# A change to a kernel

A Trainium2 kernel in raw Bass. Each change is traced through the code before it is run; then its result is given, and at the end why.

## The inputs

From the reference program:

~~~python
kernel_name = 'mk_flamingo_gated_d2_seqx_r8_d25e2c'
~~~

The reference program's inputs, by name, type and shape:

~~~text
x: float32 [8, 128, 256]
ctx_2048: float32 [8, 128, 256]
g_xattn: float32 [2]
g_ffn: float32 [2]
L0_xattn_ssm_kernel: float32 [16, 256]
L0_xattn_D: float32 [16]
L0_ffn_w_gate: float32 [256, 64]
L0_ffn_w_shared_up: float32 [256, 128]
L0_ffn_w_shared_down: float32 [64, 256]
L0_ffn_w_up: float32 [64, 256, 64]
L0_ffn_w_down: float32 [64, 32, 256]
L1_xattn_time_decay: float32 [256]
L1_xattn_time_first: float32 [256]
L1_ffn_gate_weight: float32 [8, 256]
L1_ffn_w_gate: float32 [8, 176, 256]
L1_ffn_w_up: float32 [8, 176, 256]
L1_ffn_w_down: float32 [8, 256, 176]
L1_ffn_w_shared_gate: float32 [352, 256]
L1_ffn_w_shared_up: float32 [352, 256]
L1_ffn_w_shared_down: float32 [256, 352]
~~~

## The kernel

This version passes the check below. Parts that the changes do not touch are left out, as marked.

~~~python
from contextlib import ExitStack
import concourse.bass as bass
from concourse import mybir
F32 = mybir.dt.float32
F32R = mybir.dt.float32r
BF16 = mybir.dt.bfloat16
U32 = mybir.dt.uint32
I32 = mybir.dt.int32
ALU = mybir.AluOpType
ACT = mybir.ActivationFunctionType
AX = mybir.AxisListType
P = 128
B, R, C = 8, 128, 256
NT = C // P
HEADS, HD = 16, 8
HG = 4
NHG = HEADS // HG
HB = B // 2
KW = HD * HD
BLK = NT * HG
LN_EPS = 1e-5
KT = 3
CP = KT * P
# ... lines 24 to 26 left out
WD0 = [min(CE0, ES0 - a) * H0 for a in range(0, ES0, CE0)]
CH0 = len(WD0)
UW0 = 2 * sum(WD0)
NK0 = sum(-(-w // P) for w in WD0)
E1, H1, TOP1, HS1 = 8, 176, 2, 352
ES1 = E1 + HS1 // H1
CF1 = CP // ES1
WD1 = [ES1 * min(CF1, H1 - a) for a in range(0, H1, CF1)]
CH1 = len(WD1)
UW1 = 2 * sum(WD1)
NK1 = sum(-(-w // P) for w in WD1)
Q1 = CH0 * B
L0 = 4
W0 = NT * UW0 + NK0 * C
NP0 = 16
PC0 = W0 // NP0
NPZ, NPL = 1, 6
GR1 = 4
NU1 = GR1 * B
PCU1 = NT * UW1 // NU1
ND1 = NK1
DPR = 3 * KT
D1_OVER = -(-DPR * C // (2 * CP))
DP0 = ND1 - KT - 2
DOWNS0 = [list(range(a, b)) for a, b in ((0, 0), (0, 0), (0, 3), (3, 5), (5, 7), (7, DP0))]
Z0_POOL = (0, 1, 2, 3)
LAG = 3
Q_END = Q1 + CH1 * B
DOWNS1 = [list(range(DP0 + a, DP0 + b)) for a, b in ((0, 1), (1, 3), (3, ND1 - DP0), (0, 0), (0, 0))]
PIECES0 = (1, 2, 4, 5)
SPLITS0 = (0, 1, 3, 4)
RT0, RT1 = 11, 11
EK, EV, WK = 4, 2, 8
Y0 = 4
S_GATE, S_TD, S_FS = 0, 4, 4 + NT
S_WG0 = S_FS + NT
S_WG1 = S_WG0 + NT * E0
SMALL = S_WG1 + NT * E1
def build(nc, small_d, x, ctx_t, ctx_rev, conv_pad, w0, w1, taps_d, out):
    es = ExitStack()
    with es:
        def sb(name, shape, dt=F32, stack=es):
            return stack.enter_context(nc.sbuf_tensor(name, shape, dt))
        def pb(name, shape):
            return es.enter_context(nc.psum_tensor(name, shape, F32))
        def sem(name):
            return es.enter_context(nc.semaphore(name))
# ... lines 74 to 79 left out
        xs = sb("xs", [P, B, C])
# ... lines 81 to 84 left out
        w0_lo = sb("w0_lo", [P, W0], F32R)
# ... lines 86 to 96 left out
        bst = sb("bst", [P, 6])
        mv = sb("mv", [P, 2])
        ve = sb("ve", [P, 1])
# ... lines 100 to 108 left out
        tz = sb("tz", [P, 2, HG, 2 * P], stack=a_stage)
        z = sb("z", [P, NT, HG, B * KW], stack=a_stage)
        qt = sb("qt", [P, NT, B, R], stack=a_stage)
        prod = sb("prod", [P, 4, B * KW], stack=a_stage)
        oc = sb("oc", [P, NT, B, R], stack=a_stage)
# ... lines 114 to 156 left out
        U = [pb(f"U{i}", [P, 2, 512]) for i in range(2)]
        HT = [pb(f"HT{i}", [P, 512]) for i in range(2)]
        DN = pb("DN", [P, 512])
        M0 = pb("M0", [P, 512])
        Y = [U[0][:, 0, :], U[0][:, 1, :], U[1][:, 0, :], U[1][:, 1, :]]
        M = [M0, HT[0], HT[1], DN] + Y
        TURN, LG, PS = M0[:, 0:C], M0[:, C:C + E0], M0[:, C + E0:C + 2 * E0]
        g1 = g[:, :, E0 - E1:E0 - E1 + ES1]
        LG1 = M0[:, C:C + E1]
        def up0(low, t, a, b):
            return (w0_hi, w0_lo)[low][:, t * UW0 + a:t * UW0 + b]
        def up1(low, t, a, b):
            return (w1u_hi, w1u_lo)[low][:, t * UW1 + a:t * UW1 + b]
        def down0(low, k):
            return (w0_hi, w0_lo)[low][:, NT * UW0 + k * C:NT * UW0 + (k + 1) * C]
        def down1_at(k):
            return (k // DPR) * UW0 + (k % DPR) * C
        def down1(low, k):
            return (w0_hi, w0_lo)[low][:, down1_at(k):down1_at(k) + C]
        ctx_in = [sem(f"ctx_in{i}") for i in range(NT)]
        x_in = [sem(f"x_in{i}") for i in range(2)]
        small_in, ct_in, out_done = sem("small_in"), sem("ct_in"), sem("out_done")
        toep0_in, toep_in = sem("toep0_in"), sem("toep_in")
        w0_in = [sem(f"w0_in{i}") for i in range(L0)]
        w1_in = [sem(f"w1_in{i}") for i in range(L0)]
        down1_in = [sem(f"down1_in{j}") for j in range(CH1)]
        pad_in, with_d, taps_out = sem("pad_in"), sem("with_d"), sem("taps_out")
        memset_ok, const_ok, iota_ok = sem("memset_ok"), sem("const_ok"), sem("iota_ok")
        passed_dve, passed_pool = sem("passed_dve"), sem("passed_pool")
        setup_dve, setup_act = sem("setup_dve"), sem("setup_act")
        s0_hi, s0_lo = sem("s0_hi"), sem("s0_lo")
        s1_hi, s1_lo = sem("s1_hi"), sem("s1_lo")
        qstep, qvar_ok, qrstd_ok, qn_ok = sem("qstep"), sem("qvar_ok"), sem("qrstd_ok"), sem("qn_ok")
        qT_ps, qT_ok = sem("qT_ps"), sem("qT_ok")
        z_dve, z_pool, z0_pool = sem("z_dve"), sem("z_pool"), sem("z0_pool")
        conv_ps, oc_ok = sem("conv_ps"), sem("oc_ok")
        prod_ok = sem("prod_ok")
        oT_ps, x1_ok = sem("oT_ps"), sem("x1_ok")
        ln_step, var_ok, rstd_ok, xn_ok = sem("ln_step"), sem("var_ok"), sem("rstd_ok"), sem("xn_ok")
        xT_ps, xT_ok, xT_hi_ok, xT_lo_ok = sem("xT_ps"), sem("xT_ok"), sem("xT_hi_ok"), sem("xT_lo_ok")
        lg_ps, nmx_ok, exp_ok, route, mask_ok = sem("lg_ps"), sem("nmx_ok"), sem("exp_ok"), sem("route"), sem("mask_ok")
        pos_ps, g_ok, run_ok = sem("pos_ps"), sem("g_ok"), sem("run_ok")
        up_ps, sil_ok, av_ok, hw_ok = sem("up_ps"), sem("sil_ok"), sem("av_ok"), sem("hw_ok")
        hT_ps, hT_hi_ok, hT_lo_ok, down_ps = sem("hT_ps"), sem("hT_hi_ok"), sem("hT_lo_ok"), sem("down_ps")
        x2_ok, x4_ok, pad_ok, hpad_ok = sem("x2_ok"), sem("x4_ok"), sem("pad_ok"), sem("hpad_ok")
        ln2_step, var2_ok, rstd2_ok, xn2_ok = sem("ln2_step"), sem("var2_ok"), sem("rstd2_ok"), sem("xn2_ok")
        kT_ps, ek_ok, ev_ok, wk = sem("kT_ps"), sem("ek_ok"), sem("ev_ok"), sem("wk")
        y_ok, yT_ps, x3_ok = sem("y_ok"), sem("yT_ps"), sem("x3_ok")
        block = es.enter_context(nc.Block())
        def tiles(width):
            return -(-width // P)
        def width0(j, last=False):
            return WD0[j] if j < CH0 else (WD1 if last else WD0)[j - CH0]
        def width1(j):
            return WD1[j % CH1]
        def pieces0(columns):
            return -(-columns // PC0)
        def z_dve_count(hg, h):
            own = [i for i in range(HG) if i not in Z0_POOL]
            return HG + len(own) * (hg - 1) + own.index(h) + 1 if hg else h + 1
        def dyn(t, b):
            if isinstance(b, int):
                return t[:, b]
            return t[:, bass.ds(b, 1)].rearrange("p o c -> p (o c)")
        def ctx_of(b):
            if isinstance(b, int):
                return ct[:, :, b, :]
            return ct[:, :, bass.ds(b, 1), :].rearrange("p t o r -> p t (o r)")
        @block.sync
        def _(sp):
            def toeplitz(hg, signal):
                src = bass.AP(taps_d.tensor, hg * (HG * 3 * P), [[1, P], [3 * P, HG], [1, 2 * P]])
                sp.dma_start(tz[:, hg % 2], src).then_inc(signal, 16)
            sp.dma_start(padded[:], conv_pad).then_inc(pad_in, 16)
            sp.dma_start(cr[:, 0], ctx_rev[:, 0]).then_inc(ctx_in[0], 16)
            sp.wait_ge(with_d, 1)
            sp.dma_start(taps_d, padded[:, 0:3 * P]).then_inc(taps_out, 16)
            for i in range(2):
                half = slice(i * HB, (i + 1) * HB)
                sp.dma_start(xs[:, half], x[half].rearrange("b r c -> r b c")).then_inc(x_in[i], 16)
            sp.wait_ge(taps_out, 16)
            toeplitz(0, toep0_in)
            sp.dma_start(small[:], small_d).then_inc(small_in, 16)
            sp.dma_start(cr[:, 1], ctx_rev[:, 1]).then_inc(ctx_in[1], 16)
            toeplitz(1, toep_in)
            for i in range(L0):
                part = slice(i * W0 // L0, (i + 1) * W0 // L0)
                sp.dma_start(w0_raw[:, part], w0[:, part]).then_inc(w0_in[i], 16)
            for hg in range(2, NHG):
                sp.wait_ge(toep_in, 16 * (hg - 1))
                sp.wait_ge(conv_ps, BLK * (hg - 1))
                toeplitz(hg, toep_in)
            sp.wait_ge(x1_ok, B)
            for i in range(L0):
                part = slice(i * NT * UW1 // L0, (i + 1) * NT * UW1 // L0)
                sp.dma_start(w1_raw[:, part], w1[:, part]).then_inc(w1_in[i], 16)
                if i == 0:
                    sp.dma_start(ct[:], ctx_t).then_inc(ct_in, 16)
            sp.wait_ge(up_ps, CH0 * (B - 1) + D1_OVER)
            for j in range(CH1):
                at, src, n = down1_at(KT * j), NT * UW1 + KT * j * C, tiles(WD1[j]) * C
                sp.dma_start(w0_raw[:, at:at + n], w1[:, src:src + n])\
                    .then_inc(down1_in[j], 16)
            with sp.Fori(0, B) as b:
                sp.wait_ge(x4_ok, b + 1)
                sp.dma_start(out[bass.ds(b, 1)].rearrange("b r c -> r (b c)"), dyn(xs, b)).then_inc(out_done, 16)
            sp.wait_ge(out_done, 16 * B)
        @block.gpsimd
        def _(pool):
# ... lines 266 to 275 left out
            pool.wait_ge(const_ok, 4)
            def z_of(t, hg, h, signal):
                rows = cr[:, t, :, bass.ds(hg * (HG * HD) + h * HD, HD)]
                pool.tensor_tensor(z[:, t, h, :].rearrange("p (b i j) -> p b i j", b=B, i=HD),
                                   rows.unsqueeze(3).to_broadcast([P, B, HD, HD]),
                                   rows.unsqueeze(2).to_broadcast([P, B, HD, HD]), ALU.mult).then_inc(signal, 1)
            def low0(m):
                pool.wait_ge(s0_hi, m + 1)
                at = bass.ds(m * PC0, PC0)
                pool.tensor_tensor(w0_lo[:, at], w0_raw[:, at], w0_hi[:, at].bitcast(F32),
                                   ALU.subtract).then_inc(s0_lo, 1)
            for i in range(2):
                half = slice(i * HB, (i + 1) * HB)
                pool.wait_ge(qvar_ok, i + 1)
                pool.tensor_tensor(rsq[:, half], veq[:, half], nhalf[:, half], ALU.pow).then_inc(qrstd_ok, 1)
            pool.wait_ge(ctx_in[1], 16)
            for h in range(HG):
                z_of(1, 0, h, z_pool)
            pool.wait_ge(ctx_in[0], 16)
            with pool.Fori(0, NHG - 1) as hg:
                for h in range(HG):
                    pool.wait_ge(conv_ps, BLK * hg + NT * (h + 1))
                    z_of(1, hg + 1, h, z_pool)
                    if h in Z0_POOL:
                        z_of(0, hg + 1, h, z0_pool)
                    if h < NPZ:
                        low0(NPZ * hg + h)
            for m in range(NPZ * (NHG - 1), NP0 - NPL):
                low0(m)
            def rstd(n):
                pool.wait_ge(var_ok, n + 1)
                pool.tensor_tensor(rs[:], ve[:], nhalf[:, 0:1], ALU.pow).then_inc(rstd_ok, 1)
            def rstd2(b):
                pool.wait_ge(var2_ok, b + 1)
                pool.tensor_tensor(rs2[:], ve2[:], nhalf[:, 0:1], ALU.pow).then_inc(rstd2_ok, 1)
            def xT_low(n, par):
                pool.wait_ge(xT_hi_ok, n + 1)
                pool.tensor_tensor(xT_lo[:, par], xT[:], xT_hi[:, par].bitcast(F32), ALU.subtract)\
                    .then_inc(xT_lo_ok, 1)
            def weigh(q, par, weights, experts, width):
                pool.wait_ge(av_ok, q + 1)
                if not (isinstance(q, int) and q < 2):
                    pool.wait_ge(hT_ps, q - 1)
                pool.tensor_tensor(hw[:, par, 0:width].rearrange("p (e h) -> p e h", e=experts),
                                   av[:, 0:width].rearrange("p (e h) -> p e h", e=experts),
                                   weights.unsqueeze(2).to_broadcast([P, experts, width // experts]), ALU.mult)\
                    .then_inc(hw_ok, 1)
            def weigh0(q, c, par):
                experts = WD0[c] // H0
                weigh(q, c % 2, g[:, par, c * CE0:c * CE0 + experts], experts, WD0[c])
            def weigh1(q, c, par):
                weigh(q, (CH1 * par + c) % 2, g1[:, par, :], ES1, WD1[c])
            def low_up1(m):
                pool.wait_ge(s1_hi, m + 1)
                at = bass.ds(m * PCU1, PCU1)
                pool.tensor_tensor(w1u_lo[:, at], w1_raw[:, at], w1u_hi[:, at].bitcast(F32),
                                   ALU.subtract).then_inc(s1_lo, 1)
            def with_values(b):
                pool.wait_ge(ct_in, 16)
                pool.wait_ge(ek_ok, EK * b + EK)
                pool.tensor_tensor(ev[:], ek[:], ctx_of(b), ALU.mult).then_inc(ev_ok, 1)
                pool.tensor_tensor(own_v[:], own_k[:], ctx_of(b), ALU.mult).then_inc(ev_ok, 1)
            def divided(b):
                pool.wait_ge(kT_ps, b + 1)
                pool.sem_inc(passed_pool, 1)
                pool.tensor_copy(yt[:, :, 0:1], ctx_of(b)[:, :, 0:1]).then_inc(y_ok, 1)
                pool.wait_ge(wk, WK * b + WK)
                pool.tensor_tensor(yt[:, :, 1:R], own_v[:, :, 1:R], ek[:, :, 1:R], ALU.mult).then_inc(y_ok, 1)
            def low_down1(k):
                pool.wait_ge(s1_hi, NU1 + k + 1)
                at = down1_at(k)
                pool.tensor_tensor(w0_lo[:, at:at + C], w0_raw[:, at:at + C], w0_hi[:, at:at + C].bitcast(F32),
                                   ALU.subtract).then_inc(s1_lo, 1)
            def step0(b, par, first, last):
                q = CH0 * b + LAG
                for k in range(CH0):
                    c, tile_par = (k + LAG) % CH0, par if k < CH0 - LAG else 1 - par
                    if k == 0:
                        if not first:
                            rstd2(b - 1)
                        rstd(b + 1)
                    if k == 1:
                        xT_low(b + 1, 1 - par)
                    if k == 2 and first:
                        low0(NP0 - 1)
                    if k == CH0 - LAG:
                        pool.wait_ge(g_ok, b + 2)
                    if k == 4 and not first:
                        divided(b - 1)
                    (weigh1 if last and c < LAG else weigh0)(q + k, c, tile_par)
                    if k == 2 and not first:
                        with_values(b - 1)
                    if last:
                        for m in DOWNS0[k]:
                            low_down1(m)
                    elif first and k > 1:
                        for m in (2 * k - 4, 2 * k - 3):
                            low_up1(m)
                    elif not first and k in PIECES0:
                        low_up1(GR1 * b + (GR1 + PIECES0.index(k)))
            rstd(0)
            low0(NP0 - NPL)
            xT_low(0, 0)
            low0(NP0 - NPL + 1)
            low0(NP0 - NPL + 2)
            pool.wait_ge(g_ok, 1)
            for c in range(LAG):
                weigh0(c, c, 0)
                if c < LAG - 1:
                    low0(NP0 - LAG + c)
            step0(0, 0, True, False)
            with pool.Fori(0, (B - 2) // 2) as i:
                for k in range(2):
                    step0(2 * i + (k + 1), 1 - k, False, False)
            step0(B - 1, 1, False, True)
            def step1(b, par, first, last):
                q = CH1 * b + (Q1 + LAG)
                for k in range(CH1 if not last else CH1 - LAG):
                    if k == 0:
                        if first:
                            rstd2(B - 1)
                        if not last:
# ... lines 398 to 402 left out
                    if k == 4 and first:
                        divided(B - 1)
                    weigh1(q + k, (k + LAG) % CH1, par if k < CH1 - LAG else 1 - par)
                    if first:
                        for m in DOWNS1[k]:
                            low_down1(m)
                    if k == 1 and first:
                        with_values(B - 1)
            step1(0, 0, True, False)
            with pool.Fori(0, (B - 2) // 2) as i:
                for k in range(2):
# ... lines 414 to 416 left out
        def _(act):
# ... lines 418 to 432 left out
            def turned(n, par):
                act.wait_ge(xT_ps, n + 1)
                act.activation(xT[:].rearrange("p t r -> p (t r)"), TURN, ACT.Copy).then_inc(xT_ok, 1)
                act.activation(xT_hi[:, par].rearrange("p t r -> p (t r)"), TURN, ACT.Copy).then_inc(xT_hi_ok, 1)
            def exp0(b):
                act.wait_ge(lg_ps, b + 1)
                act.activation(es0[:], LG, ACT.Exp, scale=-1.0).then_inc(exp_ok, 1)
            def exp1(b):
                act.wait_ge(nmx_ok, b + 1)
                act.activation(es0[:, 0:E1], LG1, ACT.Exp, bias=nmx[:, 0:1]).then_inc(exp_ok, 1)
            def ek_of(b):
                act.wait_ge(kT_ps, b + 1)
                act.wait_ge(setup_dve, 4)
                for dst, bias in ((ek, nmax), (own_k, umin)):
                    for t in range(NT):
                        act.activation(dst[:, t, :], TURN[:, t * R:(t + 1) * R], ACT.Exp, bias=bias[:, t:t + 1])\
                            .then_inc(ek_ok, 1)
            def silu(q, par, width):
                act.wait_ge(up_ps, q + 1)
                if not (isinstance(q, int) and q == 0):
                    act.wait_ge(av_ok, q)
                act.activation(sil[:, 0:width], U[par][:, 0, 0:width], ACT.Silu).then_inc(sil_ok, 1)
            def high(q, par, width):
                act.wait_ge(hT_ps, q + 1)
                if not (isinstance(q, int) and q < 2):
                    act.wait_ge(down_ps, q - 1)
                n = tiles(width) * P
                act.activation(hT_hi[:, par, 0:n], HT[par][:, 0:n], ACT.Copy).then_inc(hT_hi_ok, 1)
            def split_up1(m):
                at = bass.ds(m * PCU1, PCU1)
                act.activation(w1u_hi[:, at], w1_raw[:, at], ACT.Copy).then_inc(s1_hi, 1)
            def split_down1(k):
                if k % KT == 0:
                    act.wait_ge(down1_in[k // KT], 16)
                at = down1_at(k)
                act.activation(w0_hi[:, at:at + C], w0_raw[:, at:at + C], ACT.Copy).then_inc(s1_hi, 1)
            def step0(b, par, first, last):
                q = CH0 * b + LAG
                for k in range(CH0):
                    silu(q + k, (k + LAG) % 2, width0(k + LAG, last))
                    if k == 1:
                        turned(b + 1, 1 - par)
                    high(q + (k - 2), (k + LAG) % 2, width0(k + 1, last))
                    if last:
                        for m in DOWNS0[k]:
                            split_down1(m)
                    elif first and k > 1:
                        if k == 2:
                            act.wait_ge(w1_in[0], 16)
                        for m in (2 * k - 4, 2 * k - 3):
                            split_up1(m)
                    elif not first and k in SPLITS0:
                        split_up1(GR1 * b + (GR1 + SPLITS0.index(k)))
                    if k == 1:
                        if last:
                            exp1(0)
                        else:
                            exp0(b + 1)
                        if not first:
                            ek_of(b - 1)
# ... lines 493 to 504 left out
            def step1(b, par, first, last):
# ... lines 506 to 520 left out
                if last:
                    high(Q_END - 2, (Q_END - 2) % 2, WD1[CH1 - 2])
                    high(Q_END - 1, (Q_END - 1) % 2, WD1[CH1 - 1])
            step1(0, 0, True, False)
            with act.Fori(0, (B - 2) // 2) as i:
                for k in range(2):
                    step1(2 * i + (k + 1), 1 - k, False, False)
            step1(B - 1, 1, False, True)
        @block.tensor
        def _(pe):
            def turn(dst, src):
                return pe.transpose(dst, src, ident[:])
            pe.wait_ge(const_ok, 4)
            def q_turn(b):
                pe.wait_ge(qn_ok, b + 1)
                if b >= 4:
                    pe.wait_ge(qT_ok, b - 3)
                for t in range(NT):
                    mm = turn(M[b % 4][:, t * P:(t + 1) * P], qn[:, b, t * P:(t + 1) * P])
                mm.then_inc(qT_ps, 1)
            def conv(hg, h, t):
                k = NT * h + t
                tap, bank = tz[:, hg % 2, h], Y[k % Y0]
                if t == 0:
                    if h == 0:
                        if hg == 0:
                            pe.wait_ge(toep0_in, 16)
                        else:
                            pe.wait_ge(toep_in, 16 * hg)
                    if hg > 0 and h in Z0_POOL:
                        pe.wait_ge(z0_pool, len(Z0_POOL) * (hg - 1) + Z0_POOL.index(h) + 1)
                    else:
                        pe.wait_ge(z_dve, z_dve_count(hg, h))
                pe.wait_ge(prod_ok, BLK * hg + k + 1)
                if t == 0:
                    mm = pe.matmul(bank, tap[:, 0:P], z[:, 0, h, :], start=True, stop=True)
                else:
                    pe.matmul(bank, tap[:, P:2 * P], z[:, 0, h, :], start=True, stop=False)
                    pe.wait_ge(z_pool, HG * hg + h + 1)
                    mm = pe.matmul(bank, tap[:, 0:P], z[:, 1, h, :], start=False, stop=True)
                mm.then_inc(conv_ps, 1)
            conv(0, 0, 0)
            for b in range(B):
                q_turn(b)
            conv(0, 0, 1)
            for hg in range(NHG):
                for h in range(1 if hg == 0 else 0, HG):
                    for t in range(NT):
                        conv(hg, h, t)
            pe.wait_ge(oc_ok, BLK * NHG)
            for b in range(B):
                for t in range(NT):
                    mm = turn(M[b][:, t * P:(t + 1) * P], oc[:, t, b, :])
                mm.then_inc(oT_ps, 1)
            def pre(n):
                pe.wait_ge(xn_ok, n + 1)
                for t in range(NT):
                    mm = turn(TURN[:, t * P:(t + 1) * P], xn[:, t * P:(t + 1) * P])
                mm.then_inc(xT_ps, 1)
            def logits(n, w, dst):
                pe.wait_ge(xT_hi_ok, n + 1)
                if not (isinstance(n, int) and n == 0):
                    pe.wait_ge(exp_ok, n)
                for t in range(NT):
                    mm = pe.matmul(dst, xT[:, t, :], w[:, t, :], start=(t == 0), stop=(t == NT - 1))
                mm.then_inc(lg_ps, 1)
            def places(b):
                pe.wait_ge(mask_ok, b + 1)
                pe.wait_ge(run_ok, b + 1)
                pe.matmul(PS, tri[:], maskb[:], start=True, stop=False)
                pe.matmul(PS, ones[:], run[:], start=False, stop=True).then_inc(pos_ps, 1)
            def up(q, n, xpar, c, upar, w, widths):
                width = widths[c]
                if not (isinstance(q, int) and q < 2):
                    pe.wait_ge(av_ok, q - 1)
                if isinstance(q, int) and q < 2:
                    pe.wait_ge(x1_ok, B - 2 + 2 * q)
                if isinstance(q, int) and q < CH0:
                    pe.wait_ge(s0_lo, pieces0((NT - 1) * UW0 + 2 * (c * CP + width)))
# ... lines 600 to 602 left out
                for i, (xp, t, low) in enumerate(parts):
                    if c == 0 and i == 2 * NT:
                        pe.wait_ge(xT_lo_ok, n + 1)
                    for half in range(2):
                        a = 2 * c * widths[0] + half * width
                        mm = pe.matmul(U[upar][:, half, 0:width], xp[:, xpar, t, :], w(low, t, a, a + width),
                                       start=(i == 0), stop=(i == len(parts) - 1))
                mm.then_inc(up_ps, 1)
            def turn_h(q, par, width):
                pe.wait_ge(hw_ok, q + 1)
                if not (isinstance(q, int) and q < 2):
                    pe.wait_ge(hT_lo_ok, q - 1)
                for k in range(tiles(width)):
                    mm = turn(HT[par][:, k * P:(k + 1) * P], hw[:, par, k * P:(k + 1) * P])
                mm.then_inc(hT_ps, 1)
            def down(q, par, c, widths, w, free=None):
                n, chunks = tiles(widths[c]), len(widths)
                if isinstance(q, int) and q < CH0:
# ... lines 621 to 625 left out
                for i, (h, k, low) in enumerate(parts):
                    if i == 2 * n:
                        pe.wait_ge(hT_lo_ok, q + 1)
                    mm = pe.matmul(DN[:, 0:C], h[:, par, k * P:(k + 1) * P], w(low, c * KT + k),
                                   start=(c == 0 and i == 0), stop=(c == chunks - 1 and i == len(parts) - 1))
                mm.then_inc(down_ps, 1)
            def kT(b):
                pe.wait_ge(xn2_ok, b + 1)
                pe.wait_ge(xT_hi_ok, b + 3)
                for t in range(NT):
                    mm = turn(TURN[:, t * P:(t + 1) * P], xn2[:, t * P:(t + 1) * P])
                mm.then_inc(kT_ps, 1)
            def yT(b):
                pe.wait_ge(y_ok, 2 * b + 2)
                for t in range(NT):
                    mm = turn(TURN[:, t * P:(t + 1) * P], yt[:, t, :])
                mm.then_inc(yT_ps, 1)
            def step0(b, par, first, last):
                q = CH0 * b + LAG
                for k in range(CH0):
                    c = (k + LAG) % CH0
                    if k < CH0 - LAG:
                        up(q + k, b, par, c, c % 2, up0, WD0)
                    elif last:
                        if c == 0:
                            pe.wait_ge(s1_lo, NU1)
                        up(q + k, b + 1, 1 - par, c, c % 2, up1, WD1)
                    else:
                        up(q + k, b + 1, 1 - par, c, c % 2, up0, WD0)
                    turn_h(q + (k - 2), c % 2, width0(k + 1, last))
                    if k == 1:
                        pre(b + 1)
                    down(q + (k - LAG), (c + 1) % 2, k, WD0, down0, (x2_ok, b) if k == 0 and not first else None)
                    if k == 1:
                        if not first:
                            kT(b - 1)
                        logits(b + 1, wg1 if last else wg0, LG1 if last else LG)
                    if k == CH0 - LAG and not last:
                        places(b + 1)
                if not first:
                    yT(b - 1)
# ... lines 667 to 709 left out
        def _(dve):
            def after(ins, s, value):
                ins.then_inc(s, 1)
                dve.wait_ge(s, value)
                dve.sem_inc(passed_dve, 1)
# ... lines 715 to 719 left out
            dve.sem_inc(prod_ok, Y0)
            def z_of(hg, h):
                rows = cr[:, 0, :, bass.ds(hg * (HG * HD) + h * HD, HD)]
                dve.tensor_tensor(z[:, 0, h, :].rearrange("p (b i j) -> p b i j", b=B, i=HD),
                                  rows.unsqueeze(3).to_broadcast([P, B, HD, HD]),
                                  rows.unsqueeze(2).to_broadcast([P, B, HD, HD]), ALU.mult).then_inc(z_dve, 1)
            dve.wait_ge(ctx_in[0], 16)
            for h in range(HG):
                z_of(0, h)
            for i in range(2):
                half = range(i * HB, (i + 1) * HB)
                dve.wait_ge(x_in[i], 16)
                for b in half:
                    dve.bn_stats(bstq[:, b, :], xs[:, b, :]).then_inc(qstep, 1)
                dve.wait_ge(qstep, (2 * i + 1) * HB)
                dve.sem_inc(passed_dve, 1)
                for b in half:
                    dve.bn_aggr(mvq[:, b, :], bstq[:, b, :]).then_inc(qstep, 1)
                dve.wait_ge(qstep, (2 * i + 2) * HB)
                dve.tensor_scalar(veq[:, i * HB:(i + 1) * HB], mvq[:, i * HB:(i + 1) * HB, 1], LN_EPS, None,
                                  ALU.add).then_inc(qvar_ok, 1)
            for b in range(B):
                if b % HB == 0:
                    dve.wait_ge(qrstd_ok, b // HB + 1)
                dve.tensor_scalar(qn[:, b, :], xs[:, b, :], mvq[:, b, 0:1], rsq[:, b:b + 1],
                                  ALU.subtract, ALU.mult).then_inc(qn_ok, 1)
            dve.wait_ge(small_in, 16)
            dve.tensor_scalar(nmax[:], fs, 0.0, -1.0, ALU.max, ALU.mult).then_inc(setup_dve, 1)
            dve.tensor_scalar(umin[:], fs, 0.0, None, ALU.min).then_inc(setup_dve, 1)
            dve.tensor_scalar(tdc[:], td, 80.0, None, ALU.min).then_inc(setup_dve, 1)
            dve.wait_ge(qT_ok, B)
            def sum_rows(hg, k):
                h, t = k // NT, k % NT
                dve.wait_ge(prod_ok, BLK * hg + (k + 1 + Y0))
                dve.tensor_reduce(oc[:, t, :, bass.ds(hg * (HG * HD) + h * HD, HD)],
                                  prod[:, k % 4, :].rearrange("p (b i j) -> p b j i", b=B, i=HD),
                                  AX.X, ALU.add).then_inc(oc_ok, 1)
            def step(hg, last):
                for k in range(BLK):
                    h, t = k // NT, k % NT
                    dve.wait_ge(conv_ps, BLK * hg + (k + 1))
                    if k >= 4:
                        dve.wait_ge(oc_ok, BLK * hg + (k - 3))
                    q = qt[:, t, :, bass.ds(hg * (HG * HD) + h * HD, HD)]
                    dve.tensor_tensor(prod[:, k % 4, :].rearrange("p (b i j) -> p b i j", b=B, i=HD),
                                      Y[k % Y0].rearrange("p (b i j) -> p b i j", b=B, i=HD),
                                      q.unsqueeze(3).to_broadcast([P, B, HD, HD]), ALU.mult)\
                        .then_inc(prod_ok, 1)
                    if t == NT - 1 and not last and h not in Z0_POOL:
                        z_of(hg + 1, h)
                    if k > 0:
                        sum_rows(hg, k - 1)
                sum_rows(hg, BLK - 1)
                dve.wait_ge(oc_ok, BLK * (hg + 1))
            with dve.Fori(0, NHG - 1) as hg:
                step(hg, False)
            step(NHG - 1, True)
            def tile_of(b):
                return dyn(xs, b)
            def stats(n, b, ready, count):
                dve.wait_ge(ready, count)
                dve.sem_inc(passed_dve, 1)
                after(dve.bn_stats(bst[:], tile_of(b)), ln_step, 2 * n + 1)
                after(dve.bn_aggr(mv[:], bst[:]), ln_step, 2 * n + 2)
                dve.tensor_scalar(ve[:], mv[:, 1:2], LN_EPS, None, ALU.add).then_inc(var_ok, 1)
            def normed(n, b):
                if not (isinstance(n, int) and n == 0):
                    dve.wait_ge(xT_ps, n)
                dve.wait_ge(rstd_ok, n + 1)
                dve.tensor_scalar(xn[:], tile_of(b), mv[:, 0:1], rs[:, 0:1], ALU.subtract, ALU.mult)\
                    .then_inc(xn_ok, 1)
            def add_conv(b):
                dve.wait_ge(oT_ps, b + 1)
                dve.scalar_tensor_tensor(out=xs[:, b, :], in0=M[b][:, 0:C], scalar=gt[:, 0:1],
                                         in1=xs[:, b, :], op0=ALU.mult, op1=ALU.add).then_inc(x1_ok, 1)
            dve.wait_ge(setup_act, 3)
            add_conv(0)
            stats(0, 0, x1_ok, 1)
            add_conv(1)
            add_conv(2)
            normed(0, 0)
            for b in range(3, B):
                add_conv(b)
            dve.memset(run[:], 0.0).then_inc(run_ok, 1)
            dve.memset(sa[:, :, 0:1], 0.0).then_inc(pad_ok, 1)
            dve.memset(sb_[:, :, 0:1], 1.0).then_inc(pad_ok, 1)
            dve.memset(g[:, :, E0:ES0], 1.0).then_inc(pad_ok, 1)
            dve.wait_ge(pad_ok, 3)
            def best(top, experts, at):
                after(dve.max(v8[:], sc[:, 0:experts]), route, at + 1)
                after(dve.max_index(i8[:], v8[:], sc[:, 0:experts]), route, at + 2)
                after(dve.tensor_copy(f8[:], i8[:]), route, at + 3)
                dve.tensor_tensor(eq[:, 0:top, 0:experts],
                                  iota0[:, 0:experts].unsqueeze(1).to_broadcast([P, top, experts]),
                                  f8[:, 0:top].unsqueeze(2).to_broadcast([P, top, experts]),
                                  ALU.is_equal).then_inc(route, 1)
            def chosen(top, experts, at):
                dve.wait_ge(route, at + 4)
                after(dve.tensor_reduce(mask[:, 0:experts], eq[:, 0:top, 0:experts].rearrange("p k e -> p e k"),
                                        AX.X, ALU.add), route, at + 5)
            def route0(b):
                at = RT0 * b
                dve.wait_ge(exp_ok, b + 1)
                after(dve.tensor_scalar(sc[:], es0[:], 1.0, None, ALU.add), route, at + 1)
                after(dve.reciprocal(sc[:], sc[:]), route, at + 2)
                best(TOP0, E0, at + 2)
            def chosen0(b):
                chosen(TOP0, E0, RT0 * b + 2)
                dve.tensor_copy(maskb[:], mask[:]).then_inc(mask_ok, 1)
            def scores0(b):
                at = RT0 * b + 7
                dve.tensor_tensor(msc[:], mask[:], sc[:], ALU.mult).then_inc(route, 1)
                dve.tensor_reduce(den[:], v8[:, 0:TOP0], AX.X, ALU.add).then_inc(route, 1)
                dve.wait_ge(route, at + 2)
                dve.reciprocal(rden[:], den[:]).then_inc(route, 1)
            def weights0(b, par):
                at = RT0 * b + 10
                dve.wait_ge(pos_ps, b + 1)
                if not (isinstance(b, int) and b == 0):
                    dve.wait_ge(hw_ok, CH0 * b - CH0 + 1)
                dve.wait_ge(route, at)
                after(dve.scalar_tensor_tensor(out=g[:, par, 0:E0], in0=PS, scalar=float(CAP0), in1=msc[:],
                                               op0=ALU.is_lt, op1=ALU.mult), route, at + 1)
                dve.tensor_scalar(g[:, par, 0:E0], g[:, par, 0:E0], rden[:, 0:1], None, ALU.mult).then_inc(g_ok, 1)
                dve.tensor_tensor(run[:], run[:], maskb[:], ALU.add).then_inc(run_ok, 1)
            def logit_max(b):
                dve.wait_ge(lg_ps, b + (B + 1))
                dve.tensor_reduce(nmx[:], LG1, AX.X, ALU.max, negate=True).then_inc(nmx_ok, 1)
            def route1(b):
                at = RT1 * b + RT0 * B
                dve.wait_ge(exp_ok, b + (B + 1))
                after(dve.tensor_reduce(den[:], es0[:, 0:E1], AX.X, ALU.add), route, at + 1)
                after(dve.reciprocal(rden[:], den[:]), route, at + 2)
                after(dve.tensor_scalar(sc[:, 0:E1], es0[:, 0:E1], rden[:, 0:1], None, ALU.mult), route, at + 3)
                best(TOP1, E1, at + 3)
            def weights1(b, par):
                at = RT1 * b + RT0 * B
                chosen(TOP1, E1, at + 3)
                dve.tensor_tensor(msc[:, 0:E1], mask[:, 0:E1], sc[:, 0:E1], ALU.mult).then_inc(route, 1)
                dve.tensor_reduce(den[:], v8[:, 0:TOP1], AX.X, ALU.add).then_inc(route, 1)
                dve.wait_ge(route, at + 10)
                after(dve.reciprocal(rden[:], den[:]), route, at + 11)
                dve.tensor_scalar(g1[:, par, 0:E1], msc[:, 0:E1], rden[:, 0:1], None, ALU.mult).then_inc(g_ok, 1)
            def act_of(q, par, width):
                dve.wait_ge(sil_ok, q + 1)
                if not (isinstance(q, int) and q == 0):
                    dve.wait_ge(hw_ok, q)
                dve.tensor_tensor(av[:, 0:width], sil[:, 0:width], U[par][:, 1, 0:width], ALU.mult).then_inc(av_ok, 1)
            def low(q, par, width):
                dve.wait_ge(hT_hi_ok, q + 1)
                n = tiles(width) * P
                dve.tensor_tensor(hT_lo[:, par, 0:n], HT[par][:, 0:n], hT_hi[:, par, 0:n].bitcast(F32),
                                  ALU.subtract).then_inc(hT_lo_ok, 1)
            def add(q, b, gate, done):
                dve.wait_ge(down_ps, q)
                dve.scalar_tensor_tensor(out=tile_of(b), in0=DN[:, 0:C], scalar=gt[:, gate:gate + 1],
                                         in1=tile_of(b), op0=ALU.mult, op1=ALU.add).then_inc(done, 1)
            def stats2(b):
                dve.wait_ge(x2_ok, b + 1)
                dve.sem_inc(passed_dve, 1)
                after(dve.bn_stats(bst2[:], tile_of(b)), ln2_step, 2 * b + 1)
            def variance2(b):
                after(dve.bn_aggr(mv2[:], bst2[:]), ln2_step, 2 * b + 2)
                dve.tensor_scalar(ve2[:], mv2[:, 1:2], LN_EPS, None, ALU.add).then_inc(var2_ok, 1)
            def normed2(b):
                dve.wait_ge(rstd2_ok, b + 1)
                dve.tensor_scalar(xn2[:], tile_of(b), mv2[:, 0:1], rs2[:, 0:1], ALU.subtract, ALU.mult)\
                    .then_inc(xn2_ok, 1)
            def scan(b, dst, src, ready):
                dve.wait_ge(*ready)
                for t in range(NT):
                    dve.tensor_tensor_scan(dst[:, t, 1:R + 1], dc[:, t:t + 1].to_broadcast([P, R]),
                                           src[:, t, :], 0.0, ALU.mult, ALU.add).then_inc(wk, 1)
            def denominator(b):
                dve.wait_ge(wk, WK * b + 2)
                dve.wait_ge(ev_ok, EV * b + 1)
                dve.tensor_tensor(ek[:], own_k[:], sb_[:, :, 0:R], ALU.add).then_inc(wk, 1)
            def numerator(b):
                dve.wait_ge(wk, WK * b + 6)
                dve.wait_ge(ev_ok, EV * b + EV)
                dve.tensor_tensor(own_v[:], own_v[:], sa[:, :, 0:R], ALU.add).then_inc(wk, 1)
            def inverse(b, t):
                dve.wait_ge(wk, WK * b + 3)
                dve.reciprocal(ek[:, t, :], ek[:, t, :]).then_inc(wk, 1)
            def add_y(b):
                dve.wait_ge(yT_ps, b + 1)
                dve.scalar_tensor_tensor(out=tile_of(b), in0=TURN, scalar=gt[:, 1:2],
                                         in1=tile_of(b), op0=ALU.mult, op1=ALU.add).then_inc(x3_ok, 1)
            def step0(b, par, first, last):
                q = CH0 * b + LAG
                def act(k):
                    act_of(q + k, (k + LAG) % 2, width0(k + LAG, last))
                def low_of(k):
                    low(q + (k - 2), (k + LAG) % 2, width0(k + 1, last))
                if not first:
                    stats2(b - 1)
                    variance2(b - 1)
                if last:
                    stats(B, 0, x3_ok, 1)
                else:
                    stats(b + 1, b + 1, x1_ok, B)
                act(0)
                if not first:
                    normed2(b - 1)
                normed(b + 1, 0 if last else b + 1)
                low_of(0)
                act(1)
                low_of(1)
                if last:
                    logit_max(0)
                    route1(0)
                else:
                    route0(b + 1)
                act(2)
                low_of(2)
                if last:
                    weights1(0, 1 - par)
                else:
                    chosen0(b + 1)
                if not first:
                    scan(b - 1, sb_, ek, (ek_ok, b * EK))
                    denominator(b - 1)
                act(3)
                low_of(3)
                if not last:
                    scores0(b + 1)
                if not first:
                    inverse(b - 1, 0)
                    scan(b - 1, sa, ev, (ev_ok, EV * b - 1))
                if not last:
                    weights0(b + 1, 1 - par)
                if not first:
                    numerator(b - 1)
                    inverse(b - 1, 1)
                act(4)
                low_of(4)
                act(5)
                low_of(5)
                add(q + LAG, b, 2, x2_ok)
                if not first:
                    add_y(b - 1)
# ... lines 961 to 976 left out
                def act(k):
                    act_of(q + k, (CH1 * par + LAG + k) % 2, width1(k + LAG))
                def low_of(k):
                    low(q + (k - 2), (CH1 * par + LAG + k) % 2, width1(k + 1))
# ... lines 981 to 1025 left out
_SHAPE = (B, R, C)
def kernel(x, ctx_2048, g_xattn, g_ffn, L0_xattn_ssm_kernel, L0_xattn_D, L0_ffn_w_gate, L0_ffn_w_shared_up,
# ... lines 1028 to 1034 left out
    def channels_first(a):
        return a.reshape(NT, P, -1).transpose(1, 0, 2).reshape(P, -1)
    def rows_first(a):
        return a.reshape(-1, P, C).transpose(1, 0, 2).reshape(P, -1)
# ... lines 1039 to 1045 left out
    def gate_value(gate, value, widths):
        ends = np.cumsum(widths)
        return channels_first(np.concatenate([w[:, e - n:e] for e, n in zip(ends, widths) for w in (gate, value)],
                                             axis=1))
    def padded_rows(w):
        return rows_first(np.concatenate([w, np.zeros((-len(w) % P, C), f32)]))
# ... lines 1052 to 1057 left out
    def by_chunk(experts, shared):
        w = np.concatenate([experts, shared]).reshape(ES1, H1, C)
        return [w[:, a:a + CF1].reshape(-1, C) for a in range(0, H1, CF1)]
# ... lines 1061 to 1064 left out
    def on_all(a):
        return np.broadcast_to(np.asarray(a).reshape(1, -1), (P, np.size(a)))
# ... lines 1067 to 1074 left out
    args = [nc.dram_tensor(k, v.shape, F32, kind="ExternalInput").ap() for k, v in arrays.items()]
    args.append(nc.dram_tensor("taps_with_d", (HEADS, 3 * P), F32, kind="Internal").ap())
    args.append(nc.dram_tensor("out_x", _SHAPE, F32, kind="ExternalOutput").ap())
# ... lines 1078 to 1081 left out
~~~

## The check

Each version is built for the chip and then run in the instruction-level simulator with its race detector on. The run must end, and the outputs must be finite and agree with the reference within bounds. A version can fail by a data race, a semaphore race, a deadlock, NaN or inf, wrong values, a read of memory that it has not written, or a refusal by the build. The simulator fills memory that was never written with NaN and refuses most reads of bytes that still belong to an earlier tile.

## Change 1, to the kernel above

~~~diff
--- before.py
+++ after.py
@@ -40,7 +40,7 @@
 W0 = NT * UW0 + NK0 * C
 NP0 = 16
 PC0 = W0 // NP0
-NPZ, NPL = 1, 6
+NPZ, NPL = 1, 7
 GR1 = 4
 NU1 = GR1 * B
 PCU1 = NT * UW1 // NU1
@@ -49,7 +49,6 @@
 D1_OVER = -(-DPR * C // (2 * CP))
 DP0 = ND1 - KT - 2
 DOWNS0 = [list(range(a, b)) for a, b in ((0, 0), (0, 0), (0, 3), (3, 5), (5, 7), (7, DP0))]
-Z0_POOL = (0, 1, 2, 3)
 LAG = 3
 Q_END = Q1 + CH1 * B
 DOWNS1 = [list(range(DP0 + a, DP0 + b)) for a, b in ((0, 1), (1, 3), (3, ND1 - DP0), (0, 0), (0, 0))]
@@ -189,8 +188,9 @@
         qstep, qvar_ok, qrstd_ok, qn_ok = sem("qstep"), sem("qvar_ok"), sem("qrstd_ok"), sem("qn_ok")
         qT_ps, qT_ok = sem("qT_ps"), sem("qT_ok")
         z_dve, z_pool, z0_pool = sem("z_dve"), sem("z_pool"), sem("z0_pool")
-        conv_ps, oc_ok = sem("conv_ps"), sem("oc_ok")
+        conv_ps, oc_ok, oc0_ok = sem("conv_ps"), sem("oc_ok"), sem("oc0_ok")
         prod_ok = sem("prod_ok")
+        first_ok = sem("first_ok")
         oT_ps, x1_ok = sem("oT_ps"), sem("x1_ok")
         ln_step, var_ok, rstd_ok, xn_ok = sem("ln_step"), sem("var_ok"), sem("rstd_ok"), sem("xn_ok")
         xT_ps, xT_ok, xT_hi_ok, xT_lo_ok = sem("xT_ps"), sem("xT_ok"), sem("xT_hi_ok"), sem("xT_lo_ok")
@@ -211,9 +211,6 @@
             return WD1[j % CH1]
         def pieces0(columns):
             return -(-columns // PC0)
-        def z_dve_count(hg, h):
-            own = [i for i in range(HG) if i not in Z0_POOL]
-            return HG + len(own) * (hg - 1) + own.index(h) + 1 if hg else h + 1
         def dyn(t, b):
             if isinstance(b, int):
                 return t[:, b]
@@ -234,8 +231,9 @@
             for i in range(2):
                 half = slice(i * HB, (i + 1) * HB)
                 sp.dma_start(xs[:, half], x[half].rearrange("b r c -> r b c")).then_inc(x_in[i], 16)
-            sp.wait_ge(taps_out, 16)
-            toeplitz(0, toep0_in)
+                if i == 0:
+                    sp.wait_ge(taps_out, 16)
+                    toeplitz(0, toep0_in)
             sp.dma_start(small[:], small_d).then_inc(small_in, 16)
             sp.dma_start(cr[:, 1], ctx_rev[:, 1]).then_inc(ctx_in[1], 16)
             toeplitz(1, toep_in)
@@ -296,8 +294,7 @@
                 for h in range(HG):
                     pool.wait_ge(conv_ps, BLK * hg + NT * (h + 1))
                     z_of(1, hg + 1, h, z_pool)
-                    if h in Z0_POOL:
-                        z_of(0, hg + 1, h, z0_pool)
+                    z_of(0, hg + 1, h, z0_pool)
                     if h < NPZ:
                         low0(NPZ * hg + h)
             for m in range(NPZ * (NHG - 1), NP0 - NPL):
@@ -538,37 +535,45 @@
                 for t in range(NT):
                     mm = turn(M[b % 4][:, t * P:(t + 1) * P], qn[:, b, t * P:(t + 1) * P])
                 mm.then_inc(qT_ps, 1)
-            def conv(hg, h, t):
+            def conv_own(hg, h, t):
                 k = NT * h + t
-                tap, bank = tz[:, hg % 2, h], Y[k % Y0]
                 if t == 0:
                     if h == 0:
                         if hg == 0:
                             pe.wait_ge(toep0_in, 16)
                         else:
                             pe.wait_ge(toep_in, 16 * hg)
-                    if hg > 0 and h in Z0_POOL:
-                        pe.wait_ge(z0_pool, len(Z0_POOL) * (hg - 1) + Z0_POOL.index(h) + 1)
+                    if hg > 0:
+                        pe.wait_ge(z0_pool, HG * (hg - 1) + h + 1)
                     else:
-                        pe.wait_ge(z_dve, z_dve_count(hg, h))
+                        pe.wait_ge(z_dve, h + 1)
+                    pe.wait_ge(prod_ok, BLK * hg + k + 1)
+                    pe.matmul(Y[k % Y0], tz[:, hg % 2, h, 0:P], z[:, 0, h, :], start=True, stop=True)\
+                        .then_inc(conv_ps, 1)
+                else:
+                    pe.wait_ge(z_pool, HG * hg + h + 1)
+                    pe.matmul(Y[k % Y0], tz[:, hg % 2, h, 0:P], z[:, 1, h, :], start=False, stop=True)\
+                        .then_inc(conv_ps, 1)
+            def conv_first(hg, h):
+                k = NT * h + 1
                 pe.wait_ge(prod_ok, BLK * hg + k + 1)
-                if t == 0:
-                    mm = pe.matmul(bank, tap[:, 0:P], z[:, 0, h, :], start=True, stop=True)
-                else:
-                    pe.matmul(bank, tap[:, P:2 * P], z[:, 0, h, :], start=True, stop=False)
-                    pe.wait_ge(z_pool, HG * hg + h + 1)
-                    mm = pe.matmul(bank, tap[:, 0:P], z[:, 1, h, :], start=False, stop=True)
-                mm.then_inc(conv_ps, 1)
-            conv(0, 0, 0)
+                pe.matmul(Y[k % Y0], tz[:, hg % 2, h, P:2 * P], z[:, 0, h, :], start=True, stop=False)
+            conv_own(0, 0, 0)
+            conv_first(0, 0)
             for b in range(B):
                 q_turn(b)
-            conv(0, 0, 1)
+            conv_own(0, 0, 1)
             for hg in range(NHG):
                 for h in range(1 if hg == 0 else 0, HG):
-                    for t in range(NT):
-                        conv(hg, h, t)
-            pe.wait_ge(oc_ok, BLK * NHG)
+                    conv_own(hg, h, 0)
+                    conv_first(hg, h)
+                    conv_own(hg, h, 1)
             for b in range(B):
+                if b == 0:
+                    pe.wait_ge(oc_ok, BLK * NHG - NT)
+                    pe.wait_ge(oc0_ok, NT)
+                if b == 1:
+                    pe.wait_ge(oc_ok, BLK * NHG)
                 for t in range(NT):
                     mm = turn(M[b][:, t * P:(t + 1) * P], oc[:, t, b, :])
                 mm.then_inc(oT_ps, 1)
@@ -748,32 +753,49 @@
             dve.tensor_scalar(umin[:], fs, 0.0, None, ALU.min).then_inc(setup_dve, 1)
             dve.tensor_scalar(tdc[:], td, 80.0, None, ALU.min).then_inc(setup_dve, 1)
             dve.wait_ge(qT_ok, B)
-            def sum_rows(hg, k):
+            def weighted(hg, k, batches, signal):
                 h, t = k // NT, k % NT
-                dve.wait_ge(prod_ok, BLK * hg + (k + 1 + Y0))
-                dve.tensor_reduce(oc[:, t, :, bass.ds(hg * (HG * HD) + h * HD, HD)],
-                                  prod[:, k % 4, :].rearrange("p (b i j) -> p b j i", b=B, i=HD),
-                                  AX.X, ALU.add).then_inc(oc_ok, 1)
-            def step(hg, last):
-                for k in range(BLK):
-                    h, t = k // NT, k % NT
+                n = batches.stop - batches.start
+                q = qt[:, t, batches, bass.ds(hg * (HG * HD) + h * HD, HD)]
+                at = slice(batches.start * KW, batches.stop * KW)
+                dve.tensor_tensor(prod[:, k % 4, at].rearrange("p (b i j) -> p b i j", b=n, i=HD),
+                                  Y[k % Y0][:, at].rearrange("p (b i j) -> p b i j", b=n, i=HD),
+                                  q.unsqueeze(3).to_broadcast([P, n, HD, HD]), ALU.mult).then_inc(signal, 1)
+            def sum_rows(hg, k, batches, signal):
+                h, t = k // NT, k % NT
+                at = slice(batches.start * KW, batches.stop * KW)
+                dve.tensor_reduce(oc[:, t, batches, bass.ds(hg * (HG * HD) + h * HD, HD)],
+                                  prod[:, k % 4, at].rearrange("p (b i j) -> p b j i",
+                                                               b=batches.stop - batches.start, i=HD),
+                                  AX.X, ALU.add).then_inc(signal, 1)
+            every = slice(0, B)
+            def step(hg, units):
+                for k in range(units):
                     dve.wait_ge(conv_ps, BLK * hg + (k + 1))
                     if k >= 4:
                         dve.wait_ge(oc_ok, BLK * hg + (k - 3))
-                    q = qt[:, t, :, bass.ds(hg * (HG * HD) + h * HD, HD)]
-                    dve.tensor_tensor(prod[:, k % 4, :].rearrange("p (b i j) -> p b i j", b=B, i=HD),
-                                      Y[k % Y0].rearrange("p (b i j) -> p b i j", b=B, i=HD),
-                                      q.unsqueeze(3).to_broadcast([P, B, HD, HD]), ALU.mult)\
-                        .then_inc(prod_ok, 1)
-                    if t == NT - 1 and not last and h not in Z0_POOL:
-                        z_of(hg + 1, h)
+                    weighted(hg, k, every, prod_ok)
                     if k > 0:
-                        sum_rows(hg, k - 1)
-                sum_rows(hg, BLK - 1)
-                dve.wait_ge(oc_ok, BLK * (hg + 1))
+                        dve.wait_ge(prod_ok, BLK * hg + (k + Y0))
+                        sum_rows(hg, k - 1, every, oc_ok)
+                dve.wait_ge(prod_ok, BLK * hg + (units + Y0))
+                sum_rows(hg, units - 1, every, oc_ok)
+                dve.wait_ge(oc_ok, BLK * hg + units)
             with dve.Fori(0, NHG - 1) as hg:
-                step(hg, False)
-            step(NHG - 1, True)
+                step(hg, BLK)
+            step(NHG - 1, BLK - NT)
+            ends = range(BLK - NT, BLK)
+            dve.wait_ge(conv_ps, BLK * NHG)
+            for k in ends:
+                weighted(NHG - 1, k, slice(0, 1), first_ok)
+            for i, k in enumerate(ends):
+                dve.wait_ge(first_ok, i + 1)
+                sum_rows(NHG - 1, k, slice(0, 1), oc0_ok)
+            for k in ends:
+                weighted(NHG - 1, k, slice(1, B), prod_ok)
+            for i, k in enumerate(ends):
+                dve.wait_ge(prod_ok, BLK * NHG - NT + i + 1 + Y0)
+                sum_rows(NHG - 1, k, slice(1, B), oc_ok)
             def tile_of(b):
                 return dyn(xs, b)
             def stats(n, b, ready, count):
~~~

### Trace

1. The diff, hunk by hunk.
- `NPL` goes from 6 to 7. It indexes the Pool pieces `low0(m)`: buffers `w0_raw`, `w0_hi`, `w0_lo`, semaphores `s0_hi`, `s0_lo`.
- `Z0_POOL` and `z_dve_count` go; Pool always makes z tile 0 for hg+1 and signals `z0_pool`.
- New semaphores `oc0_ok` and `first_ok`.
- SP issues `toeplitz(0, toep0_in)` between the two x loads.
- PE: `conv` is split into `conv_own` and `conv_first`. The first half of a t=1 sum is issued before its `z_pool` wait and, for unit 1, before the eight `q_turn`. The turns of `oc` for batch 0 wait on `oc_ok` and `oc0_ok`.
- DVE: `weighted` and `sum_rows` take a batch slice. The last two units run as batch 0 first, then batches 1 to 7.

2. SP order. `toeplitz(0)` needs `taps_out`, and `sp.wait_ge(taps_out, 16)` still stands right before it. The second x load merely follows. The DVE waits on `x_in[1]`, which is still raised. Closed.

3. z production. The old tuple held all four heads, so Pool already made every z of tile 0 for hg+1. Hg=0 comes from DVE with `z_dve` counts 1 to 4, matched by `pe.wait_ge(z_dve, h + 1)`. For hg=1, h=0 PE waits `z0_pool` 1; for hg=3, h=3 it waits 4*2+4=12, and Pool gives 3*4=12. Overwriting z is guarded by `conv_ps` at 8*hg+2(h+1), which both units of that head have raised. Closed.

4. Is the open PSUM group safe? `conv_first(0, 0)` starts Y[1] = `U[0][:, 1, :]`. The eight `q_turn` write M[0..3] = M0, HT0, HT1, DN, all other banks. `conv_own(0, 0, 1)` then adds with `start=False`. The Trainium skill states that matmuls start and complete in program order, and that `first_mm` clears only its own bank, so the partial sum survives. The `prod_ok` wait for odd k sits in `conv_first` (8*hg+k+1), before the first write to that bank, and the `z_pool` wait precedes the only read of z tile 1. Closed.

5. DVE counts. `prod_ok` starts at 4. In hg=0, k=1 writes product 1, then `sum_rows` 0 waits 0+1+4=5, which one product gives. At k=4, slot 0 is reused after `oc_ok` 1. In the last group `step(3, 6)` ends with `prod_ok` 34 and the wait `oc_ok` 24+6=30. Units 6 and 7 use slots 2 and 3, whose sums (k=2, 3) are within those 30. `conv_ps` 32 covers both banks. `first_ok` reaches 1 and 2, `oc0_ok` 2. The remainder waits `prod_ok` 32-2+1+4=35, then 36: exactly 34 plus one and two. `oc_ok` ends at 32.

6. PE turns. Batch 0 needs `oc_ok` 30 and `oc0_ok` 2, so all of `oc[:, t, 0, :]` is written. It goes to M0, while DVE may still read Y[2] and Y[3] in U[1]; the banks differ. Batch 1 waits 32, so M[4..7] = Y are free. The late DVE sums write batches 1 to 7 only, disjoint from the batch 0 read. Closed.

7. The Pool pieces. With `NPZ`=1 and `NHG`=4 the Fori gives `low0(NPZ * hg + h)` = 0, 1, 2. `range(NPZ * (NHG - 1), NP0 - NPL)` is `range(3, 9)`: 3 to 8. After `rstd(0)`: `low0(NP0 - NPL)` = 9, then +1 = 10 and +2 = 11. In the `LAG` loop, `low0(NP0 - LAG + c)` for c = 0, 1 gives 13 and 14. In the first `step0`, `low0(NP0 - 1)` gives 15.

8. Is 12 produced anywhere? Before the change the three calls gave 10, 11, 12, and the set was complete. Now no printed call gives 12. The left-out Pool lines are before `low0` is defined (266 to 275), or in or after `step1`, which runs after all of `step0`. So only 15 pieces exist during `step0`, and `s0_lo` peaks at 15 there.

9. Who reads piece 12? It covers columns 12*PC0 to 13*PC0 of `w0_lo`, from three quarters of W0. `DOWNS0` has six entries, so `CH0` is 6. With chunks of at most 384, `NT * UW0` is about two thirds of W0, so piece 12 lies among the down weights, `down0(low, k)`. At six full chunks W0 = 13824 and PC0 = 864: piece 12 is 10368 to 11232, and chunk 1 reads 9984 to 10752, chunk 2 10752 to 11520. Lines 24 to 26 are left out, so these widths are illustrative.

10. Does a count hide the hole? Increments carry no piece number: the thirteenth comes from piece 13. The wait in `down` is partly left out. A wait by columns would ask 13 for chunk 1, which piece 13 satisfies, so PE multiplies by `w0_lo` columns never written. `w0_lo` comes from the outer stack, not `a_stage`, and its only visible writer is `low0`. A later chunk of the same form would ask 16, which never comes, so a hang stands behind the read. Up chunks need only about 11 pieces, and those are written contiguously.

11. Weighing. The convolution rewrite closes. The skipped piece 12 is certain on every schedule. The first consequence expected is PE reading unwritten bytes of `w0_lo` in the first `down` of chunk 1 (filled with NaN). If a left-out wait blocks sooner, or the simulator tolerates that read, the missing sixteenth increment would show as a hang instead. Forecast: failure by a read of memory never written.

Verdict before the run: it reads memory that it has not written, or goes out of bounds (chance of passing: 3 in 100).

### Result

The version read memory that it had not written, or went out of bounds.

~~~text
RuntimeError: Attempt to read data for sbuf tensor w0_lo (id: 10) accessed memory that's potentially conflicting with
  - w0_raw (line 68, 
~~~

## Trying a fix

Steps 7 to 10 of the trace found it: with `NPL` at 7, piece 12 has no call. The message names that piece's buffer, `w0_lo`, as read; its list, cut after `w0_raw` (line 68), gives no offset. Calling piece 12 before the `LAG` loop keeps `NPL` and piece order.

~~~diff
--- before.py
+++ after.py
@@ -376,4 +376,5 @@
             low0(NP0 - NPL + 1)
             low0(NP0 - NPL + 2)
+            low0(NP0 - NPL + 3)
             pool.wait_ge(g_ok, 1)
             for c in range(LAG):
~~~

Pool now makes pieces 0 to 8, then 9 to 12, 13 and 14, and 15: sixteen increments in column order, so a count again stands for contiguous columns. Piece 12 sits where the earlier version made it, before the wait for `g_ok`, so no new wait cycle appears. The remaining risk is the split convolution: batch 0 is turned before the last sums end, and left-out lines may reuse that storage. The printed counts close. Chance of passing: 88 in 100.

The patched version passed the check.

The pass confirms that sixteen pieces suffice for the simulated run; it says nothing of a chip, where the patched version was not run. The patch cures the fault by writing piece 12; the call brings `low0`'s own wait for `s0_hi` at 13, which the kernel before change 1 also had. The change is kept: `NPL` stays 7, and piece 9 still moves behind `rstd(0)`. The forecast's risk over storage reuse was a guess at left-out lines; the check showed no such fault.

## Why change 1 failed

The rule comes from the code: a bare count such as `s0_lo` stands for written columns only if pieces come contiguously. Before the change the ranges met: with `NPL` at 6, three calls from `NP0 - NPL` ended just below `NP0 - LAG`. At 7 they leave a gap of one.

A chip would be harmed too, because stale bytes would enter the products. `s0_lo` also stops at 15, so any wait for 16 would hang (not run).

The trace in hindsight. The forecast was right, by the right cause. Steps 7 and 8 decided it, and their recount holds.

Step 11's "(filled with NaN)" is not borne out by this run: the message refuses the read and reports no NaN. Step 10's "its only visible writer is `low0`" is false: the printed `low_down1` also writes `w0_lo`, though only from the last `step0` on, too late for batch 0's `down` reads.

Steps 9 and 10 rested on left-out widths and on the partly left-out wait in `down`, and said so. The result settles that the bad read comes before the possible hang at 16.

To carry over. When a constant that splits numbered pieces between several loops changes, list every piece index each loop produces and check that none is missing, repeated or out of the order that the waits assume. A semaphore that only counts pieces lets a later piece stand in for the skipped one.
